# A change to a kernel

A Trainium2 kernel in raw Bass. Each change is traced through the code before it is run; then its result is given, and at the end why.

## The inputs

From the reference program:

~~~python
kernel_name = 'mk_conv_preact_d4_conv_nchw16_r4_758e38'
~~~

The reference program's inputs, by name, type and shape:

~~~text
x: float32 [8, 16, 128, 128]
L0_conv_weights: float32 [16, 16, 3, 3]
L0_conv_biases: float32 [16]
L2_conv_weight: float32 [16, 16, 3, 3]
L3_conv_K: float32 [3, 3, 16, 16]
~~~

## The kernel

This version passes the check below. Parts that the changes do not touch are left out, as marked.

~~~python
import concourse.bass as bass
import numpy as np
from concourse import mybir
from contextlib import ExitStack
B, C, H, W = 8, 16, 128, 128
G = 8
GC = C // G
EPS = 1e-5
TAPS = 3
WIN = 8
OUT_ROWS = WIN - TAPS + 1
NBLK = -(-H // OUT_ROWS)
LAST_ROW = H + 1 - WIN
OP = OUT_ROWS * C
FULL = (NBLK - 1) * OUT_ROWS
SPLIT_G = [(0, 4), (4, 4), (8, 4), (12, 4), (16, 4), (20, 2)]
NG = len(SPLIT_G)
# ... lines 18 to 61 left out
def at(per, b, n=0):
    return b * per + n
def wait(eng, sem, value):
    if isinstance(value, int) and value <= 0:
        return
    eng.wait_ge(sem, value)
# ... lines 68 to 71 left out
def build(nc, x, w0, b0, w2, w3, consts, y, rows_dram):
    x1_dram = nc.dram_tensor("x1_dram", (B, H, C, W), mybir.dt.float32, kind="Internal").ap()
    f32, f32r = mybir.dt.float32, mybir.dt.float32r
    ALU, ACT, AX = mybir.AluOpType, mybir.ActivationFunctionType, mybir.AxisListType
    ctx = ExitStack()
    with ctx:
# ... lines 78 to 81 left out
        def sem(name):
            return ctx.enter_context(nc.semaphore(name))
# ... lines 84 to 103 left out
        class Conv:
            def __init__(self, name, weights, stat, d=None):
# ... lines 106 to 118 left out
                self.s_win = sem(f"win_{name}_loaded")
                self.s_stat = sem(f"stat_{name}_ready")
# ... lines 121 to 123 left out
                self.s_fix = sem(f"win_{name}_fixed")
                self.s_w = sem(f"w_{name}_ready")
                self.s_dh = sem(f"dh_{name}_ready")
                self.s_dl = sem(f"dl_{name}_ready")
                self.s_acc = sem(f"acc_{name}_ready")
                self.s_out = sem(f"out_{name}_ready")
                self.s_chain = sem(f"chain_{name}")
        class Lodger:
            def __init__(self, name, own, win, d, out, w):
                self.name, self.base, self.stat = name, own.base, own.stat
                self.win, self.d, self.out, self.w, self.scaled = win.win, d.d, out.out, w.w, w.scaled
                self.col = sb(f"col_{name}", [128, 16])
                self.mv = sb(f"mv_{name}", [128, 2, 2])
                self.bn = sb(f"bn_{name}", [128, NBLK // 3 + 1, 6])
                self.s_win = own.s_win
                self.s_stat, self.s_sum, self.s_ve, self.s_sd = own.s_stat, own.s_sum, own.s_ve, own.s_sd
                self.s_fix, self.s_w, self.s_dh, self.s_dl = own.s_fix, own.s_w, own.s_dh, own.s_dl
                self.s_acc, self.s_out, self.s_chain = own.s_acc, own.s_out, own.s_chain
# ... lines 142 to 147 stand in the diff
        x2 = sb("x2", [H, C, W])
        DN = sb("DN", [H, C, W])
        DS = sb("DS", [H, C, W])
# ... lines 151 to 155 left out
        tC = sb("tC", [128, 6, G])
        pick = sb("pick", [128, 2, G])
# ... lines 158 to 173 left out
        s_x1st = sem("x1_stored")
        s_x1_pool = sem("x1_rows_0_loaded_by_pool")
        sB_bn, sB_sum, sB_ve, sB_sd = (sem(f"rows_B_{n}") for n in ("stat", "sum", "var", "sqrt"))
        sC_bn, sC_sum, sC_ve, sC_sd = (sem(f"rows_C_{n}") for n in ("stat", "sum", "var", "sqrt"))
# ... lines 178 to 194 left out
        s_x2 = sem("x2_ready")
        s_ycol = sem("y_column_ready")
        s_y = sem("y_stored")
# ... lines 198 to 203 stand in the diff
        ON_SP, ON_ACT, ON_POOL = 0, 1, 2
# ... lines 205 to 213 stand in the diff
        n_y = OUT_ROWS + 1
        n_x1st = NG + 1
        n_xd = WIN + 2
        def is_int(b, n):
            return isinstance(b, int) and b == n
# ... lines 219 to 233 stand in the diff
            elif c is cA2 or c is cA and is_int(b, 3):
                eng.wait_ge(cA.s_acc, NG * (b - 1))
            elif not (c is cA0 or c is cA and is_int(b, 1)):
                wait(eng, c.s_acc, at(NG, b))
# ... lines 238 to 242 left out
        def load_x_rows(sp, b):
            win = A_of(b).win
            sp.wait_ge(cA.s_dl, NG * (b - 1) if is_int(b, 2) or is_int(b, 3) else at(NG, b))
            done = s_x_2 if is_int(b, 2) else cA.s_win
            for r in range(WIN):
                sp.dma_start(win[C * r:C * (r + 1), 1:NBLK - 1, :],
                             by_row(x, b, window_row(1) + r, NBLK - 2)).then_inc(done, 16)
            for k in (0, NBLK - 1):
                h0 = window_row(k)
                lo, hi = max(h0, 0), min(h0 + WIN, H)
                sp.dma_start(win[(lo - h0) * C:(hi - h0) * C, k, :],
                             x[bass.ds(b, 1), :, lo:hi, :].rearrange("b c h w -> (b h) c w")).then_inc(done, 16)
        def load_x(eng, b, queue):
            win = A_of(b).win
            eng.wait_ge(s_zero, b + 1)
            for g in range(NG):
                k0, kn = SPLIT_G[g]
                for k in range(k0, k0 + kn):
                    if k % 3 == queue:
                        h0 = window_row(k)
                        lo, hi = max(h0, 0), min(h0 + WIN, H)
                        eng.dma_start(win[(lo - h0) * C:(hi - h0) * C, k, :],
                                      x[bass.ds(b, 1), :, lo:hi, :].rearrange("b c h w -> (b h) c w"))\
                            .then_inc((s_x01p if queue == ON_POOL else s_x01)[b][g], 16)
        def rows_from_windows(eng, g, queue):
            eng.wait_ge(cA.s_out, g + 1)
            k0, kn = SPLIT_G[g]
            out = cA0.out
            for k in range(k0, k0 + kn):
                if k % 3 == queue and k < NBLK - 1:
                    eng.dma_start(x1[OUT_ROWS * k:OUT_ROWS * (k + 1), :, :], out[:, k, :])\
                        .then_inc(s_x1_pool if queue == ON_POOL else s_x1, 16)
                elif k % 3 == queue:
                    first_row = FULL - (LAST_ROW + 1)
                    eng.dma_start(x1[FULL:H, :, :], out[first_row * C:OP, k, :]).then_inc(s_x1, 16)
        def store_x1(sp, b, g):
            sp.wait_ge(cA.s_out, at(NG, b, g + 1))
            k0, kn = SPLIT_G[g]
# ... lines 281 to 286 left out
            if g == NG - 1:
                first = FULL - (LAST_ROW + 1)
                sp.dma_start(x1_dram[bass.ds(b, 1), FULL:H, :, :].rearrange("b h c w -> (b h c) w"),
                             out[first * C:OP, NBLK - 1, :]).then_inc(s_x1st, 16)
        def load_x1(sp, b):
# ... lines 292 to 294 left out
            sp.wait_ge(s_x1st, at(16 * n_x1st, b))
# ... lines 296 to 306 left out
        def store_x2(sp, b, ch):
            sp.wait_ge(s_x2, at(NCHK, b, ch + 1))
            cs = slice(NMAT * ch, NMAT * (ch + 1))
            sp.dma_start(rows_dram[1:H + 1, cs, :], x2[:, cs, :]).then_inc(s_xs, 16)
        def store_x2_edges(sp, b):
            sp.wait_ge(s_x2, at(NCHK, b, NCHK))
            sp.dma_start(rows_dram[0:1, :, :], x2[H - 1:H, :, :]).then_inc(s_xs, 16)
            sp.dma_start(rows_dram[H + 1:H + 2, :, :], x2[0:1, :, :]).then_inc(s_xs, 16)
        def load_x2(sp, b, g):
            if g == 0:
                wait(sp, cC.s_dl, at(NG, b))
                if is_int(b, 0):
                    sp.wait_ge(cA.s_dl, 3 * NG)
                sp.wait_ge(s_xs, at(16 * n_xs, b, 16 * n_xs))
            k0, kn = SPLIT_G[g]
# ... lines 322 to 325 left out
            sp.dma_start(cC.win[:, k0:k0 + regular, :], windows(OUT_ROWS * k0, regular)).then_inc(cC.s_win, 16)
            if regular < kn:
                sp.dma_start(cC.win[:, NBLK - 1:NBLK, :], windows(LAST_ROW + 1, 1)).then_inc(cC.s_win, 16)
        def windows_from_windows(sp, b):
            sp.wait_ge(cC.s_out, at(NG, b, NG))
            wait(sp, cD.s_dl, at(NG, b))
            o, w, last = cC.out, cD.win, NBLK - 1
            above = window_row(last) - OUT_ROWS * (last - 1)
            below = OUT_ROWS * last - (LAST_ROW + 1)
            sp.dma_start(w[C:C + OP, :, :], o[:, :, :]).then_inc(cD.s_win, 16)
            sp.dma_start(w[0:C, 1:last, :], o[OP - C:OP, 0:last - 1, :]).then_inc(cD.s_win, 16)
            sp.dma_start(w[0:C, last, :], o[above * C:(above + 1) * C, last - 1, :]).then_inc(cD.s_win, 16)
            sp.dma_start(w[(WIN - 1) * C:, 0:last - 1, :], o[0:C, 1:last, :]).then_inc(cD.s_win, 16)
            sp.dma_start(w[(WIN - 1) * C:, last - 1, :], o[below * C:(below + 1) * C, last, :])\
                .then_inc(cD.s_win, 16)
# ... lines 341 to 348 stand in the diff
                a0, a1 = max(k0, 1), min(k1, last)
                sp.dma_start(w[0:C, a0:a1, :], o[OP - C:OP, a0 - 1:a1 - 1, :]).then_inc(s, 16)
                b1 = min(k1, last - 1)
                sp.dma_start(w[(WIN - 1) * C:, k0:b1, :], o[0:C, k0 + 1:b1 + 1, :]).then_inc(s, 16)
            above = window_row(last) - OUT_ROWS * (last - 1)
            below = OUT_ROWS * last - (LAST_ROW + 1)
            sp.dma_start(w[0:C, last, :], o[above * C:(above + 1) * C, last - 1, :]).then_inc(s_tail[-1], 16)
            sp.dma_start(w[(WIN - 1) * C:, last - 1, :], o[below * C:(below + 1) * C, last, :])\
                .then_inc(s_tail[-1], 16)
# ... lines 358 to 364 stand in the diff
            for r in range(OUT_ROWS):
# ... lines 366 to 384 stand in the diff
            if nxt:
                load_x1(sp, i + 1)
            if is_int(i, 1):
                store_x1(sp, 3, 3)
            if has_C:
# ... lines 390 to 398 left out
            if is_int(i, 0):
                for g in range(4):
                    store_x1(sp, 2, g)
            store_x2(sp, i, 0)
            store_x2(sp, i, 1)
# ... lines 404 to 410 stand in the diff
                store_x1(sp, i + 3, 0)
                store_x1(sp, i + 3, 1)
            if has_A and not is_int(i, 0):
# ... lines 414 to 432 left out
        class Chain:
            def __init__(self, eng, s, per, b, done=0):
                self.eng, self.s, self.per, self.b, self.n = eng, s, per, b, done
            def __call__(self, ins):
                self.n += 1
                ins.then_inc(self.s, 1)
                self.eng.wait_ge(self.s, at(self.per, self.b, self.n))
        MEAN, NEG, VE, SD, T1, T2, INV, OUTB, DEV, ADD, SPARE, PART, SUM = 0, 1, 2, 3, 4, 5, 6, 7, 8, 10, 12, 13, 14
        def col(c, j, n=1, rows=128):
            return c.col[0:rows, j:j + n]
# ... lines 443 to 448 left out
        def shares(dve, link, c, b, main, last):
            rows, j = (OP, 2) if is_D(c) else (128, 0)
            link(dve.tensor_tensor(col(c, PART, rows=rows), last, share[0:rows, j + 1:j + 2], ALU.mult))
            dve.scalar_tensor_tensor(col(c, SUM, rows=rows), main, share[0:rows, j:j + 1],
                                     col(c, PART, rows=rows), ALU.mult, ALU.add).then_inc(c.s_stat, 1)
        def win_stats_1(dve, c, b, *parts):
            last = NBLK // 3
            rows, src = (OP, C_of(b).out) if is_D(c) else (128, c.win)
            per = SPLIT_G[0][1]
            for part in parts:
                if c is cA2 and part == 0:
                    dve.wait_ge(s_x_2, 16 * n_xd)
                elif c is cA and not is_int(b, 1) and part == 0:
                    dve.wait_ge(cA.s_win, at(16 * n_xd, b, -2 * 16 * n_xd))
                for j in (range(3), range(3, 6), range(6, last))[part]:
                    if is_D(c):
                        dve.wait_ge(cC.s_out, at(NG, b, (3 * j + 2) // per + 1))
                    elif is_int(b, 0) or is_int(b, 1):
                        for g in range(3 * j // per, (3 * j + 2) // per + 1):
                            dve.wait_ge(s_x01[b][g], 16 * (SPLIT_G[g][1] - on_pool(*SPLIT_G[g])))
                            dve.wait_ge(s_x01p[b][g], 16 * on_pool(*SPLIT_G[g]))
                    dve.bn_stats(c.bn[0:rows, j, :], src[:, 3 * j:3 * j + 3, :])
                if part == 2:
                    link = Chain(dve, c.s_chain, NWIN, b)
                    link(dve.bn_stats(c.bn[0:rows, last, :], src[:, NBLK - 1, :]))
                    dve.memset(col(c, SPARE), 0.0)
                    dve.bn_aggr(c.mv[0:rows, 0, :], c.bn[0:rows, 0:last, :])
                    link(dve.bn_aggr(c.mv[0:rows, 1, :], c.bn[0:rows, last, :]))
                    shares(dve, link, c, b, c.mv[0:rows, 0, 0:1], c.mv[0:rows, 1, 0:1])
                    assert link.n == NWIN_1
        def win_stats_2(dve, c, b):
            link = Chain(dve, c.s_chain, NWIN, b, NWIN_1)
            rows = OP if is_D(c) else 128
# ... lines 482 to 492 left out
            elif is_D(c):
                dve.wait_ge(cD.s_win, at(16 * n_x3, b, 16 * n_x3))
            first = dve.tensor_scalar(c.win[:, 0, :], c.win[:, 0, :], edge_keep[:, 0:1], col(c, ADD),
                                      ALU.mult, ALU.add)
            if is_tail(c, b):
                first.then_inc(s_first, 1)
# ... lines 499 to 502 left out
            if is_tail(c, b):
                dve.wait_ge(s_first, 1)
                dve.memset(col(c, SPARE), 0.0).then_inc(c.s_fix, 1)
            else:
                last_window(dve, c).then_inc(c.s_fix, 1)
            assert link.n == NWIN_1 + NWIN_2
        def last_window(dve, c):
            return dve.tensor_scalar(c.win[:, NBLK - 1, :], c.win[:, NBLK - 1, :], edge_keep[:, 1:2],
                                     col(c, ADD + 1), ALU.mult, ALU.add)
        def win_stats_3(dve, c, b):
            dve.wait_ge(c.s_sum, at(2, b, 2))
            dve.tensor_scalar(col(c, VE), misc_ps[:, c.stat + 1:c.stat + 2], EPS, None, ALU.add)\
                .then_inc(c.s_ve, 1)
        def win_stats_4(dve, c, b):
            link = Chain(dve, c.s_chain, NWIN, b, NWIN_1 + NWIN_2)
            dve.wait_ge(c.s_sd, at(1, b, 1))
            newton(dve, link, col(c, INV), col(c, VE), col(c, SD), col(c, T1), col(c, T2))
# ... lines 520 to 526 stand in the diff
                .then_inc(c.s_w, 1)
        def low_parts(dve, c, b, g):
            k0, kn = SPLIT_G[g]
            dve.wait_ge(c.s_dh, at(NG, b, g + 1))
            dve.scalar_tensor_tensor(c.d[:, 1, k0:k0 + kn, 1:W + 1], c.win[:, k0:k0 + kn, :], col(c, MEAN),
                                     c.d[:, 0, k0:k0 + kn, 1:W + 1].bitcast(f32),
                                     ALU.subtract, ALU.subtract).then_inc(c.s_dl, 1)
        def low_parts_pool(pool, c, b, g):
            k0, kn = SPLIT_G[g]
            pool.wait_ge(c.s_dh, at(NG, b, g + 1))
            pool.tensor_tensor(c.d[:, 1, k0:k0 + kn, 1:W + 1], c.win[:, k0:k0 + kn, :],
                               c.d[:, 0, k0:k0 + kn, 1:W + 1].bitcast(f32), ALU.subtract).then_inc(c.s_dl, 1)
        def high_parts(act, c, b, g):
            k0, kn = SPLIT_G[g]
            if is_D(c):
                if isinstance(b, int) and b + 4 >= B:
                    act.wait_ge(cA.s_acc, NG * B)
                else:
                    act.wait_ge(cA.s_acc, at(NG, b + 4, g + 1))
            if is_tail(c, b) and g == 2:
                act.wait_ge(s_tail[1], 16 * n_tail[1])
            if is_tail(c, b) and g == 4:
                act.wait_ge(s_tail[2], 16 * n_tail[2])
            if is_tail(c, b) and g == 5:
# ... lines 551 to 561 stand in the diff
                ins = act.activation(c.win[:, k0:k0 + kn, :], c.win[:, k0:k0 + kn, :], ACT.Identity,
                                     bias=col(c, NEG))
            ins.then_inc(c.s_dh, 1)
        def win_mean(pe, c, b):
            rows = OP if is_D(c) else 128
            pe.wait_ge(c.s_stat, at(2, b, 1))
            pe.matmul(misc_ps[:, c.stat:c.stat + 1], same_group[0:rows, :], col(c, SUM, rows=rows),
                      start=True, stop=True).then_inc(c.s_sum, 1)
        def win_var(pe, c, b):
            rows = OP if is_D(c) else 128
            pe.wait_ge(c.s_stat, at(2, b, 2))
            pe.matmul(misc_ps[:, c.stat + 1:c.stat + 2], same_group[0:rows, :], col(c, SUM, rows=rows),
                      start=True, stop=True).then_inc(c.s_sum, 1)
# ... lines 575 to 580 left out
        def row_stats_2(dve, link, st, dev, s_bn, s_sum, at_col, t, b):
# ... lines 582 to 592 left out
            dve.tensor_tensor(sq, sq, halves[:, :, 2], ALU.add).then_inc(s_bn, 1)
        def row_stats_3(dve, link, s_sum, s_ve, at_col, t, b):
# ... lines 595 to 598 left out
            dve.tensor_scalar(t[:, 2, :], t[:, 4, :], EPS, None, ALU.add).then_inc(s_ve, 1)
# ... lines 600 to 615 left out
        def row_mean_C(pe, b):
            row_mean(pe, stC, sC_bn, sC_sum, M_ROWC, b)
        def row_var_C(pe, b):
            row_var(pe, devC, sC_bn, sC_sum, M_ROWC, b)
        def conv_before(c, b):
# ... lines 621 to 627 stand in the diff
            if g == 0:
                pe.wait_ge(c.s_w, at(1, b, 1))
            pe.wait_ge(c.s_dl, at(NG, b, g + 1))
            if is_C(c):
                pe.wait_ge(s_pad, at(NG, b, g + 1))
            if g >= 2:
                pe.wait_ge(c.s_out, at(NG, b, g - 1))
            elif conv_before(c, b) is not None:
                other, image = conv_before(c, b)
                pe.wait_ge(other.s_out, at(NG, image, NG - 1 + g))
            n = 0
            for dx in range(TAPS):
                for wp, dp in ((0, 0), (0, 1), (1, 0)):
                    ins = pe.matmul(conv_ps[g % 2][0:OP, 0:kn, :], c.w[:, wp, dx * OP:(dx + 1) * OP],
                                    c.d[:, dp, k0:k0 + kn, dx:dx + W], start=n == 0, stop=n == 8)
                    n += 1
            ins.then_inc(c.s_acc, 1)
        def conv_out(act, c, b, g):
            k0, kn = SPLIT_G[g]
            act.wait_ge(c.s_acc, at(NG, b, g + 1))
            if g == 0:
                if c is cA2:
                    act.wait_ge(s_x1, x1_moved(1))
                    act.wait_ge(s_x1_pool, 16 * n_x1_pool)
                elif c is cA and not is_int(b, 1):
# ... lines 653 to 659 stand in the diff
                if c is cD:
                    wait(act, s_y, at(16 * n_y, b))
            wn = W - 1 if is_D(c) else W
            act.activation(c.out[:, k0:k0 + kn, 0:wn], conv_ps[g % 2][0:OP, 0:kn, 0:wn], ACT.Identity,
                           bias=col(c, OUTB, rows=OP)).then_inc(c.s_out, 1)
        def copy_column(pool, out, in_):
            p, *n = out.shape
            ones = ones_all[0:p, 0:int(np.prod(n))]
            if len(n) == 3:
                ones = ones.rearrange("p (a k o) -> p a k o", a=n[0], o=1)
            else:
                ones = ones.unsqueeze(2)
# ... lines 672 to 679 stand in the diff
            return SEGS * r + j + 1
        per_z = SEGS * ROUNDS
        per_zh = (STEPS - 1) * ROUNDS
        KEEP_Q = (3, 4, 5, 6, 7, 8)
        def groups_at(part, *slots, first=0):
            return {q: (part, first + n) for n, q in enumerate(slots)}
        D_SLOTS, C_SLOTS, A_SLOTS = (1, 2, 3, 5, 6, 7), (9, 10, 11, 13, 14, 15), (17, 18, 19, 21, 22, 23)
        FILL = {
            "start": {**groups_at("A2", 4, 6, 8, 10, 12, 14), **groups_at("A", 17, 19, 21, 23)},
# ... lines 689 to 697 stand in the diff
        def filler(i, q):
            part, g = FILL[kind_of(i)].get(q, (None, None))
            if part is None:
                return None
            b = {"D": i - 2, "C": i - 1, "A": i + 3, "A2": 2, "A3": 3}[part]
            return {"D": cD, "C": cC, "A": cA, "A2": cA2, "A3": cA}[part], b, g
        def pe_slot(pe, b, q):
            s, r, j = place(q)
            ch = 2 * r + s
            if j == 0:
                pe.wait_ge(s_DS, at(NCHK, b, ch + 1))
                wait(pe, s_x2, at(NCHK, b, ch - 1 if r else s - 1))
# ... lines 710 to 732 left out
        def pe_norm_T(pe, b, ch, out=None):
            pe.wait_ge(s_DN, at(NCHK, b, ch + 1))
            if out is None:
                out = spare_ps
                wait(pe, s_Ta, at(NCHK, b, ch))
# ... lines 738 to 752 left out
        def pe_cycle(pe, i, has_D, has_C, has_A, nxt, load):
            for q in range(SLOTS):
# ... lines 755 to 771 left out
                if has_A and q == 14:
                    win_var(pe, cA, i + 3)
                if nxt and q == 16:
                    pe_norm_T(pe, i + 1, 3)
                if nxt and q == 19:
# ... lines 777 to 802 stand in the diff
        def win_sqrt(act, c, b):
            act_sqrt(act, c.s_ve, c.s_sd, col(c, SD), col(c, VE), b)
# ... lines 805 to 816 left out
        def act_cycle(act, i, has_D, has_C, has_A, nxt, load):
            for q in range(SLOTS):
# ... lines 819 to 828 left out
                if is_int(i, 0) and q == 2:
                    win_sqrt(act, cA2, 2)
                if is_int(i, 0) and q in (1, 2, 3, 5, 7, 9):
                    high_parts(act, cA2, 2, (1, 2, 3, 5, 7, 9).index(q))
                if has_A and q == 14:
# ... lines 834 to 865 stand in the diff
        def dve_slot(dve, b, q):
            s, r, j = place(q)
            if j < STEPS - 1:
                dve.wait_ge(s_zh[s], at(per_zh, b, (STEPS - 1) * r + j + 1))
                dve.scalar_tensor_tensor(zl[s][:, :, :], z[s][:, :, :], ROOT[j], zh[s][:, :, :].bitcast(f32),
                                         ALU.mult, ALU.subtract).then_inc(s_zl[s], 1)
# ... lines 872 to 903 left out
        def dve_x2_scale(dve, b):
            if not is_int(b, 0):
                dve.wait_ge(s_x2, at(NCHK, b))
            dve.wait_ge(s_chainB, at(NROW_B, b, NROW_B))
            dve.tensor_scalar(sx[:, :], tB[:, 4, :], -float(2 ** STEPS), None, ALU.mult)
        def dve_rows_C_mean(dve, b):
# ... lines 910 to 925 stand in the diff
            row_stats_2(dve, link, stB, devB, sB_bn, sB_sum, M_ROWB, tB, b)
            return link
# ... lines 928 to 933 left out
        def stationary(dve, c, dy):
# ... lines 935 to 937 left out
            dve.tensor_tensor(
# ... lines 939 to 941 left out
                ALU.mult).then_inc(s_toep, 1)
            dve.wait_ge(s_toep, n)
            if dy:
                dve.tensor_tensor(base, base, tmp, ALU.add).then_inc(s_toep, 1)
                dve.wait_ge(s_toep, n + 1)
        def dve_cycle(dve, i, has_D, has_C, has_A, nxt, load):
            for q in range(SLOTS):
# ... lines 949 to 1007 left out
                if has_A and q == 15:
                    win_stats_4(dve, cA, i + 3)
                    win_weights(dve, cA, i + 3)
                if nxt and q == 17:
                    dve_abs(dve, i + 1, 3)
# ... lines 1013 to 1034 stand in the diff
                    dve.wait_ge(s_x2, at(NCHK, i, NCHK))
        def dve_end(dve):
# ... lines 1037 to 1059 stand in the diff
            if not is_int(b, 0):
                pool.wait_ge(s_z[ch % 2], at(per_z, b - 1, n_z(ch // 2, 0)))
            gs = slice(ch * NMAT // GC, (ch + 1) * NMAT // GC)
# ... lines 1063 to 1067 left out
        def pool_DS(pool, b, ch):
# ... lines 1069 to 1071 left out
            pool.tensor_tensor(DS[:, cs, :], DN[:, cs, :], scl[:, 1, cs].unsqueeze(2).broadcast_to([128, NMAT, 128]),
                               ALU.mult).then_inc(s_DS, 1)
        def pool_pads(pool, b, *groups):
            for g in groups:
                k0, kn = SPLIT_G[g]
                pool.wait_ge(cC.s_dl, at(NG, b, g + 1))
                d = cC.d[:, :, k0:k0 + kn, :]
                copy_column(pool, d[:, :, :, 0:1], d[:, :, :, W:W + 1].bitcast(f32))
                copy_column(pool, d[:, :, :, W + 1:W + 2], d[:, :, :, 1:2].bitcast(f32)).then_inc(s_pad, 1)
        def pool_cycle(pool, i, has_D, has_C, has_A, nxt, load):
# ... lines 1082 to 1102 left out
                pool_DN(pool, i + 1, 3)
            if has_C:
                pool_pads(pool, i - 1, 5)
# ... lines 1106 to 1112 stand in the diff
                low_parts_pool(pool, cA, i + 3, 3)
                low_parts_pool(pool, cA, i + 3, 4)
            if nxt:
                pool_DS(pool, i + 1, 0)
                pool_DS(pool, i + 1, 1)
            if has_A:
                low_parts_pool(pool, cA, i + 3, 5)
# ... lines 1120 to 1126 stand in the diff
            cycle(eng, 0, False, False, True, True, True)
            cycle(eng, 1, False, True, True, True, True)
            with eng.Fori(2, B - 4) as i:
                cycle(eng, i, True, True, True, True, True)
            cycle(eng, B - 4, True, True, True, True, False)
# ... lines 1132 to 1134 left out
        def load_taps(sp, c):
            sp.dma_start(c.compact[:, :, :, :].rearrange("p y x c -> p (y x c)"),
                         bass.AP(tensor=c.weights.tensor, offset=c.weights.offset,
                                 ap=[[0, WIN], [TAPS * TAPS * C, C], [1, TAPS * TAPS * C]]))\
                .then_inc(s_wld if c is cA else s_wrest, 16)
        @block.sync
        def _(sp):
# ... lines 1142 to 1146 left out
            sp.dma_start(bias[:, :], bass.AP(tensor=b0.tensor, offset=b0.offset,
                                             ap=[[0, OUT_ROWS], [1, C], [1, 1]])).then_inc(s_wrest, 16)
            load_x(sp, 1, ON_SP)
            load_x_rows(sp, 2)
            for g in range(NG):
                rows_from_windows(sp, g, ON_SP)
            load_x_rows(sp, 3)
            for g in range(NG):
                store_x1(sp, 1, g)
# ... lines 1156 to 1166 stand in the diff
        def _(pool):
            load_x(pool, 0, ON_POOL)
            pool.memset(ones_mean[:, :], 1.0 / (GC * W)).then_inc(s_init, 1)
            pool.memset(ones_var[:, :], 1.0 / (GC * H * W)).then_inc(s_init, 1)
            pool.memset(ones_all[:, :], 1.0).then_inc(s_init, 1)
            for c in (cA, cA0):
                pool.memset(c.d[:, :, :, 0:1].bitcast(f32), 0.0).then_inc(s_init, 1)
                pool.memset(c.d[:, :, :, W + 1:W + 2].bitcast(f32), 0.0).then_inc(s_init, 1)
            load_x(pool, 1, ON_POOL)
            for g in range(NG):
                rows_from_windows(pool, g, ON_POOL)
            for ch in range(NCHK):
                pool_DN(pool, 0, ch)
# ... lines 1180 to 1191 stand in the diff
            load_x(act, 1, ON_ACT)
            win_sqrt(act, cA0, 0)
            for g in range(NG):
                high_parts(act, cA0, 0, g)
# ... lines 1196 to 1227 left out
        def _(dve):
            for c in (cA0, cA, cD):
                dve.memset(c.win[:, 0, :], 0.0)
                dve.memset(c.win[:, NBLK - 1, :], 0.0).then_inc(s_zero, 1)
# ... lines 1232 to 1296 left out
~~~

## The check

Each version is built for the chip and then run in the instruction-level simulator with its race detector on. The run must end, and the outputs must be finite and agree with the reference within bounds. A version can fail by a data race, a semaphore race, a deadlock, NaN or inf, wrong values, a read of memory that it has not written, or a refusal by the build. The simulator fills memory that was never written with NaN and refuses most reads of bytes that still belong to an earlier tile.

## Change 1, to the kernel above

~~~diff
--- before.py
+++ after.py
@@ -142,6 +142,8 @@
         cA, cC = Conv("A", w0, M_A), Conv("C", w2, None)
         cD = Conv("D", w3, M_D, cA.d)
         cA0, cA2 = Lodger("A0", cA, cC, cC, cC, cC), Lodger("A2", cA, cC, cC, cC, cC)
+        cC7 = Lodger("C7", cC, cC, cC, cA, cC)
+        cD7 = Lodger("D7", cD, cA, cA, cC, cA)
         s_pad = sem("pad_C_ready")
         bias = sb("bias", [OP, 1])
         x1 = sb("x1", [H, C, W])
@@ -198,6 +200,7 @@
         s_yrow = sem("y_last_row_stored")
         s_y_sp = sem("last_y_stored_by_sp")
         s_y_pool = sem("y_stored_by_pool")
+        s_y_act = sem("last_y_stored_by_act")
         s_first, s_last = sem("first_window_fixed"), sem("last_window_fixed")
         s_tail = [sem(f"last_win_D{p}_loaded") for p in range(3)]
         block = ctx.enter_context(nc.Block())
@@ -205,9 +208,6 @@
         def on_pool(k0, kn):
             return sum(k % 3 == ON_POOL for k in range(k0, k0 + kn))
         n_x1_pool = on_pool(0, NBLK)
-        SP_Y, POOL_Y = (0, 2, 4, 5), (1, 3)
-        def windows_of(groups):
-            return sum(SPLIT_G[g][1] for g in groups)
         n_xs = NCHK + 2
         n_x2 = NG + 1
         n_x3 = 5
@@ -219,15 +219,15 @@
         def A_of(b):
             return cA0 if is_int(b, 0) else cA2 if is_int(b, 2) else cA
         def C_of(b):
-            return cC
+            return cC7 if is_int(b, B - 1) else cC
         def D_of(b):
-            return cD
+            return cD7 if is_int(b, B - 1) else cD
         def is_A(c):
             return c in (cA, cA0, cA2)
         def is_C(c):
-            return c is cC
+            return c in (cC, cC7)
         def is_D(c):
-            return c is cD
+            return c in (cD, cD7)
         def conv_done(eng, c, b):
             if is_int(b, 0) and is_C(c):
                 eng.wait_ge(cA.s_acc, 3 * NG)
@@ -341,8 +341,8 @@
         TAIL = [(k0, k1, min(k1 // SPLIT_G[0][1] + 1, NG)) for k0, k1 in ((0, 9), (9, 18), (18, NBLK))]
         n_tail = [3, 3, 5]
         def windows_from_windows_last(sp):
-            o, w, last = cC.out, cD.win, NBLK - 1
-            sp.wait_ge(cD.s_dl, NG * (B - 1))
+            o, w, last = cC7.out, cD7.win, NBLK - 1
+            sp.wait_ge(cA.s_dl, NG * B)
             for (k0, k1, groups), s in zip(TAIL, s_tail):
                 sp.wait_ge(cC.s_out, at(NG, B - 1, groups))
                 sp.dma_start(w[C:C + OP, k0:k1, :], o[:, k0:k1, :]).then_inc(s, 16)
@@ -358,7 +358,7 @@
         def y_rows(b, lo, hi):
             return y[bass.ds(b, 1), :, lo:hi, :].rearrange("b c h w -> (b h) c w")
         def store_y_last_row(sp, b):
-            sp.dma_start(y_rows(b, H - 1, H), cC.out[OP - C:OP, NBLK - 1, :]).then_inc(s_yrow, 16)
+            sp.dma_start(y_rows(b, H - 1, H), C_of(b).out[OP - C:OP, NBLK - 1, :]).then_inc(s_yrow, 16)
         def store_y_rows(sp, b):
             sp.wait_ge(cD.s_out, at(NG, b, NG))
             sp.wait_ge(s_ycol, at(1, b, 1))
@@ -366,19 +366,18 @@
                 sp.dma_start(by_row(y, b, r, NBLK - 1), cD.out[C * r:C * (r + 1), 0:NBLK - 1, :]).then_inc(s_y, 16)
             first = FULL - (LAST_ROW + 1)
             sp.dma_start(y_rows(b, FULL, H - 1), cD.out[first * C:OP - C, NBLK - 1, :]).then_inc(s_y, 16)
-        def store_y(sp, b, groups, done):
-            def rows(lo, hi):
-                return y_rows(b, lo, hi)
-            wait(sp, s_ycol, at(1, b, 1))
-            for g in groups:
-                k0, kn = SPLIT_G[g]
-                wait(sp, cD.s_out, at(NG, b, g + 1))
-                for k in reversed(range(k0, k0 + kn)):
-                    if k < NBLK - 1:
-                        sp.dma_start(rows(OUT_ROWS * k, OUT_ROWS * (k + 1)), cD.out[:, k, :]).then_inc(done, 16)
-                    else:
-                        first = FULL - (LAST_ROW + 1)
-                        sp.dma_start(rows(FULL, H - 1), cD.out[first * C:OP - C, k, :]).then_inc(done, 16)
+        def store_y(eng, b, g, queue, done):
+            if g == 0:
+                eng.wait_ge(s_ycol, b + 1)
+            eng.wait_ge(cD.s_out, at(NG, b, g + 1))
+            k0, kn = SPLIT_G[g]
+            out = D_of(b).out
+            for k in range(k0, k0 + kn):
+                if k % 3 == queue and k < NBLK - 1:
+                    eng.dma_start(y_rows(b, OUT_ROWS * k, OUT_ROWS * (k + 1)), out[:, k, :]).then_inc(done, 16)
+                elif k % 3 == queue:
+                    first = FULL - (LAST_ROW + 1)
+                    eng.dma_start(y_rows(b, FULL, H - 1), out[first * C:OP - C, k, :]).then_inc(done, 16)
         def sp_cycle(sp, i, has_D, has_C, has_A, nxt, load):
             if is_int(i, 0):
                 keep_x1(sp, i)
@@ -404,7 +403,7 @@
             if is_int(i, 0):
                 store_x1(sp, 2, 4)
                 store_x1(sp, 2, 5)
-            if has_C and not (is_int(i, B - 1) and LAST_C < NG):
+            if has_C and not is_int(i, B - 1):
                 windows_from_windows(sp, i - 1)
                 store_y_last_row(sp, i - 1)
             if has_A:
@@ -520,7 +519,10 @@
         def win_weights(dve, c, b):
             conv_weights(dve, Chain(dve, c.s_chain, NWIN, b, NWIN - 2), c, b, col(c, INV))
         def conv_weights(dve, link, c, b, inv):
-            conv_done(dve, c, b)
+            if c is cD7:
+                dve.wait_ge(cA.s_acc, NG * B)
+            else:
+                conv_done(dve, c, b)
             link(dve.scalar_tensor_tensor(c.scaled[:, :], c.base[:, :], inv, residual, ALU.mult, ALU.add))
             link(dve.tensor_copy(c.w[:, 0, :], c.scaled[:, :]))
             dve.tensor_tensor(c.w[:, 1, :], c.scaled[:, :], c.w[:, 0, :].bitcast(f32), ALU.subtract)\
@@ -551,11 +553,14 @@
                 act.wait_ge(s_last, 1)
             if g == 0:
                 act.wait_ge(c.s_fix, at(1, b, 1))
-                conv_done(act, c, b)
+                if c is not cD7:
+                    conv_done(act, c, b)
                 if c is cA:
                     wait(act, cD.s_acc, at(NG, b, -4 * NG))
                 if is_C(c):
                     act.wait_ge(c.s_win, at(16 * n_x2, b, 16 * n_x2))
+            if c is cD7:
+                act.wait_ge(cD.s_acc, at(NG, b, g + 1 - NG))
             ins = act.activation(c.d[:, 0, k0:k0 + kn, 1:W + 1], c.win[:, k0:k0 + kn, :], ACT.Identity,
                                  bias=col(c, NEG))
             if low_by_pool(c, b):
@@ -621,7 +626,13 @@
             if is_A(c):
                 return None if is_int(b, 0) else (cC, b - 4) if not isinstance(b, int) or b >= 4 else (cA, b - 1)
             if is_C(c):
+                if is_int(b, B - 1):
+                    return cC, b - 1
                 return (cA, 3) if is_int(b, 0) else (cD, b - 1)
+            if is_int(b, B - 2):
+                return cC, b + 1
+            if is_int(b, B - 1):
+                return cD, b - 1
             return (cA, b + 4) if not isinstance(b, int) or b + 4 < B else (cC, b)
         def conv_group(pe, c, b, g):
             k0, kn = SPLIT_G[g]
@@ -653,7 +664,9 @@
                     act.wait_ge(s_x1st, at(16 * n_x1st, b, -16 * n_x1st))
                 if is_C(c) and is_int(b, 0):
                     act.wait_ge(s_x1st, 16 * n_x1st * 2)
-                if c is cC:
+                if c is cC7:
+                    act.wait_ge(s_x1st, 16 * n_x1st * (B - 1))
+                if c is cC or c is cD7:
                     wait(act, cD.s_win, at(16 * n_x3, b))
                     wait(act, s_ycol, at(1, b))
                     wait(act, s_yrow, at(16, b))
@@ -672,8 +685,13 @@
             return pool.tensor_tensor(out, in_, ones, ALU.mult)
         def y_column(pool, i):
             pool.wait_ge(cC.s_out, at(NG, i, NG))
-            wait(pool, s_y, at(16 * n_y, i))
-            copy_column(pool, cD.out[:, :, W - 1:W], cC.out[:, :, W - 1:W]).then_inc(s_ycol, 1)
+            if is_int(i, B - 1):
+                pool.wait_ge(cD.s_stat, 2 * i - 1)
+                pool.wait_ge(cD.s_win, 16 * n_x3 * i)
+                pool.wait_ge(s_yrow, 16 * i)
+            else:
+                wait(pool, s_y, at(16 * n_y, i))
+            copy_column(pool, D_of(i).out[:, :, W - 1:W], C_of(i).out[:, :, W - 1:W]).then_inc(s_ycol, 1)
         def place(q):
             return q % 2, q // (2 * SEGS), (q // 2) % SEGS
         def n_z(r, j):
@@ -689,9 +707,9 @@
             "second": {**groups_at("A3", 2, 5, first=4), **groups_at("C", *C_SLOTS), **groups_at("A", *A_SLOTS)},
             "full": {**groups_at("D", *D_SLOTS), **groups_at("C", *C_SLOTS), **groups_at("A", *A_SLOTS)},
             "late": {**groups_at("D", *D_SLOTS), **groups_at("C", 9, 11, 13, 15, 17, 19)},
-            "last": {**groups_at("D", *D_SLOTS), **groups_at("C", 9, 11, 13, 15, 17, 19)},
+            "last": {**groups_at("D", 1, 3, 5, 7, 10, 13), **groups_at("C", 16, 20)},
         }
-        LAST_C = NG
+        LAST_C = 2
         def kind_of(i):
             return {0: "start", 1: "second", B - 3: "late", B - 2: "late", B - 1: "last"}.get(i, "full") \
                 if isinstance(i, int) else "full"
@@ -777,26 +795,34 @@
                     pe_norm_sums(pe, i + 1)
                 if nxt and q == 20:
                     pe_norm_spread(pe, i + 1)
-                if has_C and q == 22:
+                if has_C and not is_int(i, B - 1) and q == 22:
                     win_mean(pe, cD, i - 1)
-                if has_C and q == 23:
+                if has_C and not is_int(i, B - 1) and q == 23:
                     win_var(pe, cD, i - 1)
                 pe_slot(pe, i, q)
                 pe_filler(pe, i, q)
         def pe_end(pe):
             i = B - 1
+            for g in range(LAST_C, NG):
+                conv_group(pe, cC, i - 1, g)
+                if g == LAST_C:
+                    row_mean_C(pe, i)
+                if g == LAST_C + 1:
+                    row_var_C(pe, i)
+            for g in range(NG):
+                conv_group(pe, cC7, i, g)
+                if g == 0:
+                    win_mean(pe, cD, i - 1)
+                if g == 3:
+                    win_var(pe, cD, i - 1)
             for g in range(NG):
                 conv_group(pe, cD, i - 1, g)
                 if g == 0:
-                    row_mean_C(pe, i)
-                if g == 1:
-                    row_var_C(pe, i)
-            for g in range(NG):
-                conv_group(pe, cC, i, g)
-            win_mean(pe, cD, i)
-            win_var(pe, cD, i)
-            for g in range(NG):
-                conv_group(pe, cD, i, g)
+                    win_mean(pe, cD7, i)
+                if g == 2:
+                    win_var(pe, cD7, i)
+            for g in range(NG):
+                conv_group(pe, cD7, i, g)
         def act_sqrt(act, s_ve, s_sd, out, in_, b):
             act.wait_ge(s_ve, at(1, b, 1))
             act.activation(out, in_, ACT.Sqrt).then_inc(s_sd, 1)
@@ -834,32 +860,52 @@
                     win_sqrt(act, cA, i + 3)
                 if nxt and q == 17:
                     act_sqrt(act, sB_ve, sB_sd, tB[:, 3, :], tB[:, 2, :], i + 1)
-                if has_C and q == 22:
+                if has_C and not is_int(i, B - 1) and q == 22:
                     high_parts(act, cD, i - 1, 0)
-                if has_C and q == 23:
+                if has_C and not is_int(i, B - 1) and q == 23:
                     win_sqrt(act, cD, i - 1)
                     high_parts(act, cD, i - 1, 1)
         def act_end(act):
             i = B - 1
-            conv_out(act, cD, i - 1, 0)
+            for g in range(LAST_C, NG):
+                conv_out(act, cC, i - 1, g)
+                if g == LAST_C + 1:
+                    act_sqrt(act, sC_ve, sC_sd, tC[:, 3, :], tC[:, 2, :], i)
+            for g in range(3):
+                high_parts(act, cC7, i, g)
+            conv_out(act, cC7, i, 0)
+            high_parts(act, cC7, i, 3)
+            conv_out(act, cC7, i, 1)
+            high_parts(act, cC7, i, 4)
+            high_parts(act, cC7, i, 5)
+            conv_out(act, cC7, i, 2)
+            high_parts(act, cD, i - 1, 0)
+            conv_out(act, cC7, i, 3)
+            win_sqrt(act, cD, i - 1)
+            high_parts(act, cD, i - 1, 1)
+            conv_out(act, cC7, i, 4)
             high_parts(act, cD, i - 1, 2)
             high_parts(act, cD, i - 1, 3)
-            conv_out(act, cD, i - 1, 1)
+            conv_out(act, cC7, i, 5)
             high_parts(act, cD, i - 1, 4)
             high_parts(act, cD, i - 1, 5)
-            act_sqrt(act, sC_ve, sC_sd, tC[:, 3, :], tC[:, 2, :], i)
+            conv_out(act, cD, i - 1, 0)
+            conv_out(act, cD, i - 1, 1)
+            high_parts(act, cD7, i, 0)
+            high_parts(act, cD7, i, 1)
             conv_out(act, cD, i - 1, 2)
-            for g in range(3, NG):
-                conv_out(act, cD, i - 1, g)
-                high_parts(act, cC, i, 2 * g - 6)
-                high_parts(act, cC, i, 2 * g - 5)
-            for g in range(NG):
-                conv_out(act, cC, i, g)
-            win_sqrt(act, cD, i)
-            for g in range(NG):
-                high_parts(act, cD, i, g)
-            for g in range(NG):
-                conv_out(act, cD, i, g)
+            win_sqrt(act, cD7, i)
+            high_parts(act, cD7, i, 2)
+            conv_out(act, cD, i - 1, 3)
+            high_parts(act, cD7, i, 3)
+            conv_out(act, cD, i - 1, 4)
+            high_parts(act, cD7, i, 4)
+            conv_out(act, cD, i - 1, 5)
+            high_parts(act, cD7, i, 5)
+            for g in range(NG):
+                conv_out(act, cD7, i, g)
+                store_y(act, i, g, ON_ACT, s_y_act)
+            act.wait_ge(s_y_act, 16 * sum(k % 3 == ON_ACT for k in range(NBLK)))
         NROW_B = NROW + 1
         perN = 3
         perRC = NROW + 7
@@ -910,16 +956,17 @@
             link = Chain(dve, s_chainC, perRC, b)
             row_stats_2(dve, link, stC, devC, sC_bn, sC_sum, M_ROWC, tC, b)
             link(dve.tensor_tensor(pick[:, 0, :], tC[:, 0, :], onehot, ALU.mult))
-            link(dve.tensor_reduce(col(cC, MEAN), pick[:, 0, :], AX.X, ALU.add))
-            dve.tensor_scalar(col(cC, NEG), col(cC, MEAN), -1.0, None, ALU.mult).then_inc(cC.s_fix, 1)
-            link(dve.tensor_copy(col(cC, OUTB), col(cC, MEAN)))
+            c = C_of(b)
+            link(dve.tensor_reduce(col(c, MEAN), pick[:, 0, :], AX.X, ALU.add))
+            dve.tensor_scalar(col(c, NEG), col(c, MEAN), -1.0, None, ALU.mult).then_inc(c.s_fix, 1)
+            link(dve.tensor_copy(col(c, OUTB), col(c, MEAN)))
             return link
         def dve_rows_C_scale(dve, link, b):
             row_stats_4(dve, link, sC_sd, tC, b)
             link(dve.tensor_tensor(pick[:, 1, :], tC[:, 1, :], onehot, ALU.mult))
-            link(dve.tensor_reduce(col(cC, INV), pick[:, 1, :], AX.X, ALU.add))
+            link(dve.tensor_reduce(col(C_of(b), INV), pick[:, 1, :], AX.X, ALU.add))
         def dve_rows_C_weights(dve, link, b):
-            conv_weights(dve, link, cC, b, col(cC, INV))
+            conv_weights(dve, link, C_of(b), b, col(C_of(b), INV))
             assert link.n == perRC, link.n
         def dve_rows_B_mean(dve, b):
             link = Chain(dve, s_chainB, NROW_B, b)
@@ -1013,22 +1060,22 @@
                     dve_rows_B_end(dve, link_B, i + 1)
                 if nxt and q == 18:
                     dve_norm_top(dve, i + 1)
-                if has_C and q == 18:
+                if has_C and not is_int(i, B - 1) and q == 18:
                     win_stats_1(dve, cD, i - 1, 0)
                 if nxt and q == 19:
                     dve_norm_scale(dve, i + 1)
-                if has_C and q == 19:
+                if has_C and not is_int(i, B - 1) and q == 19:
                     win_stats_1(dve, cD, i - 1, 1)
-                if has_C and q == 20:
+                if has_C and not is_int(i, B - 1) and q == 20:
                     win_stats_1(dve, cD, i - 1, 2)
                 if q == 20:
                     dve.wait_ge(s_x2, at(NCHK, i, 2))
                     row_stats_1(dve, x2, stC, sC_bn, 0)
-                if has_C and q == 21:
+                if has_C and not is_int(i, B - 1) and q == 21:
                     win_stats_2(dve, cD, i - 1)
-                if has_C and q == 22:
+                if has_C and not is_int(i, B - 1) and q == 22:
                     win_stats_3(dve, cD, i - 1)
-                if has_C and q == 23:
+                if has_C and not is_int(i, B - 1) and q == 23:
                     win_stats_4(dve, cD, i - 1)
                     win_weights(dve, cD, i - 1)
                 if q == 23:
@@ -1037,23 +1084,31 @@
             i = B - 1
             row_stats_1(dve, x2, stC, sC_bn, 1)
             link_C = dve_rows_C_mean(dve, i)
+            win_stats_1(dve, cD, i - 1, 0)
             row_stats_3(dve, link_C, sC_sum, sC_ve, M_ROWC, tC, i)
             dve_rows_C_scale(dve, link_C, i)
+            win_stats_1(dve, cD, i - 1, 1)
             dve_rows_C_weights(dve, link_C, i)
-            for g in range(NG):
-                low_parts(dve, cC, i, g)
-            win_stats_1(dve, cD, i, 0, 1, 2)
-            win_stats_2(dve, cD, i)
-            win_stats_3(dve, cD, i)
-            win_stats_4(dve, cD, i)
-            win_weights(dve, cD, i)
+            win_stats_1(dve, cD, i - 1, 2)
+            for g in range(NG):
+                low_parts(dve, cC7, i, g)
+            win_stats_2(dve, cD, i - 1)
+            win_stats_1(dve, cD7, i, 0)
+            win_stats_3(dve, cD, i - 1)
+            win_stats_4(dve, cD, i - 1)
+            win_weights(dve, cD, i - 1)
+            win_stats_1(dve, cD7, i, 1, 2)
+            win_stats_2(dve, cD7, i)
+            win_stats_3(dve, cD7, i)
+            win_stats_4(dve, cD7, i)
+            win_weights(dve, cD7, i)
             for g in range(NG):
                 if g == 4:
                     dve.wait_ge(s_tail[2], 16 * n_tail[2])
-                    last_window(dve, cD).then_inc(s_last, 1)
+                    last_window(dve, cD7).then_inc(s_last, 1)
                 if g == 5:
                     dve.wait_ge(s_last, 1)
-                low_parts(dve, cD, i, g)
+                low_parts(dve, cD7, i, g)
         def pool_DN(pool, b, ch):
             if ch == 0:
                 pool.wait_ge(sB_bn, at(2, b, 2))
@@ -1106,7 +1161,7 @@
             if has_A:
                 low_parts_pool(pool, cA, i + 3, 0)
                 low_parts_pool(pool, cA, i + 3, 1)
-            if has_C:
+            if has_C and not is_int(i, B - 1):
                 y_column(pool, i - 1)
             if has_A:
                 low_parts_pool(pool, cA, i + 3, 2)
@@ -1120,7 +1175,7 @@
             if nxt:
                 pool_DS(pool, i + 1, 2)
                 pool_DS(pool, i + 1, 3)
-            if has_C:
+            if has_C and not is_int(i, B - 1):
                 low_parts_pool(pool, cD, i - 1, 0)
                 low_parts_pool(pool, cD, i - 1, 1)
         def cycles(eng, cycle):
@@ -1156,11 +1211,14 @@
             cycles(sp, sp_cycle)
             for g in range(NG):
                 load_x2(sp, B - 1, g)
-            store_y_rows(sp, B - 2)
+            windows_from_windows(sp, B - 2)
+            store_y_last_row(sp, B - 2)
             windows_from_windows_last(sp)
             store_y_last_row(sp, B - 1)
-            store_y(sp, B - 1, SP_Y, s_y_sp)
-            sp.wait_ge(s_y_sp, 16 * windows_of(SP_Y))
+            store_y_rows(sp, B - 2)
+            for g in range(NG):
+                store_y(sp, B - 1, g, ON_SP, s_y_sp)
+            sp.wait_ge(s_y_sp, 16 * sum(k % 3 == ON_SP for k in range(NBLK)))
             sp.wait_ge(s_y, 16 * n_y * (B - 1))
             sp.wait_ge(s_yrow, 16 * B)
         @block.gpsimd
@@ -1180,12 +1238,14 @@
             for ch in range(NCHK):
                 pool_DS(pool, 0, ch)
             cycles(pool, pool_cycle)
-            for g in range(2, NG):
+            y_column(pool, B - 2)
+            pool_pads(pool, B - 1, 0, 1, 2, 3, 4, 5)
+            for g in range(NG):
                 low_parts_pool(pool, cD, B - 2, g)
-            pool_pads(pool, B - 1, 0, 1, 2, 3, 4, 5)
             y_column(pool, B - 1)
-            store_y(pool, B - 1, POOL_Y, s_y_pool)
-            pool.wait_ge(s_y_pool, 16 * windows_of(POOL_Y))
+            for g in range(NG):
+                store_y(pool, B - 1, g, ON_POOL, s_y_pool)
+            pool.wait_ge(s_y_pool, 16 * on_pool(0, NBLK))
         @block.scalar
         def _(act):
             load_x(act, 0, ON_ACT)
~~~

### Trace

1. The hunks in order.
 - Allocation: `cC7` (win, d, w of C; out = `cA.out`) and `cD7` (win, d, w of A; out = `cC.out`), each sharing its owner's semaphores.
 - `s_y_act` is added and the `SP_Y`/`POOL_Y` helpers go.
 - `C_of`, `D_of`, `is_C`, `is_D` admit the lodgers at image 7.
 - The tail windows go from `cC7.out` to `cD7.win` after `cA.s_dl` reaches 48. `store_y_last_row` uses `C_of(b).out`.
 - `store_y` now takes k % 3 per queue. SP cycle 7 drops the D6 windows.
 - `conv_weights`, `high_parts`, `conv_before`, `conv_out` and `y_column` get image-7 waits.
 - "last" filler: D5 spread out, two C6 groups, `LAST_C = 2`.
 - `pe_end`, `act_end`, `dve_end` and the tails of SP and Pool are reordered to C6, C7, D6, D7.

2. Bytes of `cA.d`. `cD.d` and `cD7.d` are both `cA.d`. Could D7's high parts overwrite D6 operands? `act.wait_ge(cD.s_acc, at(NG, b, g + 1 - NG))` gives 42+g+1-6 = 37 at g=0, 39 at g=2 and 42 at g=5: exactly D6's group g. Low parts follow `s_dh`. Closed.

3. `cA.win` and `cA.w` for D7. SP waits `cA.s_dl, NG * B` = 48 before the tail DMAs, so A7's windows are consumed. The weights wait `cA.s_acc, NG * B`. The rows the DMAs skip (top of window 0, bottom of window 21) hold finite A data, which the `edge_keep` tensor_scalar replaces. Closed.

4. `cA.out` for C7. `act.wait_ge(s_x1st, 16 * n_x1st * (B - 1))` = 16*7*7 = 784 covers images 1 to 7. Readers of C7 (`win_stats_1`, the tail, `y_column`, the last row) all go through `C_of` or `cC7`. Closed.

5. Deadlock over the end programs.
 - PE runs C6 group 2, then row mean. Group 3 needs `cC.s_out` 38, supplied by the cycle's drains, whose exact slots are left out.
 - DVE `win_stats_1(cD,6,0)` needs s_out 36+8//4+1 = 39, that is ACT's drain of group 2. `row_stats_3` needs row var, after group 3. ACT's sqrt sits after drain 3. Part 1 needs 41, part 2 needs 42, both reachable.
 - C7: ACT does highs 0–2, drain 0, high 3, drain 1, highs 4–5, drain 2. DVE does all six lows, then `win_stats_2(cD,6)`. PE's `win_var` at g=3 waits `cD.s_stat` 14 from that call. High D6 group 0 needs s_fix from it, which needs only the mean sum after C7 group 0. No cycle.
 - D6: `win_mean(cD7)` needs s_stat 15, after s_out 48, and ACT's drain of C7 group 5 precedes the D6 drains. `win_var` at g=2 needs 16. ACT's `win_sqrt(cD7)` follows D6 drain 2, whose matmul precedes `win_var`. D7 highs wait only D6 convs. Closed on the printed lines; the `is_tail` and `low_by_pool` definitions are left out.

6. Convolution PSUM. C7 groups 0 and 1 wait `cC.s_out` 36+5+g = 41, 42. D6 waits (cC,7): 47, 48. D7 waits (cD,6): 41, 42 of `cD.s_out`. Each names the previous user of its alternating bank. The statistics columns are rewritten only after s_stat 13, 14, 15 and 16, each incremented behind DVE's previous read. Closed.

7. `cC.out` for D7. Its earlier readers are DVE statistics of C6, five window DMAs, the column copy and the image-6 last-row DMA. `y_column(7)` waits `cD.s_stat` 13, `cD.s_win` 16*5*7 = 560 and `s_yrow` 112. D7's drain waits `cD.s_win` 560, `s_ycol` 7 and `s_yrow` 112. Every reader is named, so the data question rests on whether each count means what it seems to mean.

8. `cD.s_win` at 560: image 7 uses `s_tail`, so only seven images of five DMAs increment it, and 560 is the total. `s_ycol` is raised by Pool alone. Both closed.

9. `s_yrow` at 112. SP now has `store_y_last_row(sp, B - 2)`, `windows_from_windows_last(sp)`, `store_y_last_row(sp, B - 1)`. Both stores do `.then_inc(s_yrow, 16)`. Can the second be in flight while someone waits for 112? Before the change, C7's drain began with `if c is cC:` ... `wait(act, s_yrow, at(16, b))`, that is 112, and the image-7 store followed SP's wait for C7's `s_out` 48. So the seventh store had landed before the eighth was issued.

10. Now `if c is cC or c is cD7:` leaves `cC7` out. What SP waits for between the two stores is `cA.s_dl` 48 and `cC.s_out` 42+3, 42+5 and 42+6 (TAIL groups 9//4+1 = 3, 18//4+1 = 5, and 22//4+1 = 6). Tracing back from 48: C7 drains wait `s_acc` and `s_x1st`; C7 highs wait `cC.s_win`, `s_fix`, weights and pads; ACT's interleaved D6 highs wait `cD.s_fix`, hence `cD.s_win`, which counts the window DMAs and not the last-row store. The pads follow `y_column(6)`, which waits `cC.s_out` and `s_y`. The printed `s_yrow` waits are in `conv_out` for cC or cD7, in `y_column(7)` and at SP's end; none of them precedes the eighth store.

11. Could the order of one SP queue supply this? The Trainium skill's DMA page says completion is not FIFO per issuing engine, and that two DMAs in flight sharing one semaphore can satisfy a threshold before the first has landed. With 96 from images 0–5, the value 112 can be made of, say, 10 increments of image 6 and 6 of image 7. Pool's `pool.wait_ge(s_yrow, 16 * i)` and ACT's wait at D7's drain are then met by different increments. The store of image 6 may still be reading `cC.out[OP - C:OP, 21, :]` while column W-1 or D7's output is written there.

12. Does some timing order close it? Pool reaches its wait after D6's low parts, normally long after the image-6 store, but elapsed time is not a dependency. The kernel elsewhere separates such cases: `s_tail` has one semaphore per part, `s_x_2` is apart from `cA.s_win`, and `s_x1st` is waited by the A drain before the next image stores. `s_yrow` lost the corresponding wait. The suspicion stands.

13. Remaining output stores. Queues 0, 1, 2 partition all 22 windows by k % 3: SP k=0,3,..,21 (8), ACT 7, Pool 7. Each has its own semaphore and total. Window 21 is on SP with rows FULL to H-1, and the last row is stored separately. ACT's g=0 store waits `s_ycol` 8 from Pool, whose predecessors are already done. Closed.

14. Weighing. Deadlock, weights, windows and PSUM close on the printed waits. The one unclosed place is `s_yrow`: the threshold 112 is waited by Pool and ACT while SP may already have issued the store that carries it to 128. The missing order holds on every schedule, although the wrong bytes themselves appear only on some. The forecast is a semaphore race reported at the `s_yrow` wait; the data race on `cC.out` is only its consequence.

Verdict before the run: it fails with a semaphore race (chance of passing: 20 in 100).

### Result

The version failed with a semaphore race.

~~~text
SemaphoreRace: SP (I-669) increments semaphore 203:y_last_row_stored from 112 to 128 and is not ordered after Pool (I-1175)'s wait for it >= 112, which can be met by SP (I-653) (incremented it to 112) and also by this update: on hardware the wait may pass after either.
~~~

## Trying a fix

Steps 9 to 11 found this: SP's I-653 raises `s_yrow` to 112, and I-669 to 128 without waiting, so Pool's I-1175 may count either. The same slip is on `cD.s_dl`: DVE's D7 lows are not ordered after Pool's 40 to 42, which PE awaits.

~~~diff
--- before.py
+++ after.py
@@ -1103,4 +1103,5 @@
             win_stats_4(dve, cD7, i)
             win_weights(dve, cD7, i)
+            dve.wait_ge(cD.s_dl, NG * (B - 1))
             for g in range(NG):
                 if g == 4:
@@ -1215,4 +1216,5 @@
             store_y_last_row(sp, B - 2)
             windows_from_windows_last(sp)
+            sp.wait_ge(s_yrow, 16 * (B - 1))
             store_y_last_row(sp, B - 1)
             store_y_rows(sp, B - 2)
~~~

SP's wait for 112 puts the increment to 128 after all seven counted stores, which covers the waits of Pool and ACT. DVE's wait for 42 puts its D7 increments after Pool's D6 ones. Neither wait closes a cycle: the seventh store is already issued, and Pool's D6 lows need only D6 highs, which ACT issues before any D7 work. Totals and space stay unchanged. The remaining risk is another hidden race in the left-out lines. Chance of passing: 72 in 100.

The patched version passed the check.

The run confirms that the two waits together pass the check; neither was tested alone, and nothing ran on a chip. Both add real order, so this is a cure. It gives up overlap: image 7's last-row store waits for image 6's, and DVE's D7 lows wait for Pool's D6 lows. A separate semaphore for either image-7 update could do instead. "need only D6 highs" is false: Pool's program order also puts `y_column` and `pool_pads` first.

## Why change 1 failed

For a wait for at least a count, another increment is safe when it is ordered after the wait, or after the increments that the wait counted. This comes from how the race detector judges. The added SP wait supplies the second order for `s_yrow`, and DVE's wait supplies it for `cD.s_dl`. Before the change, image 7's C drain waited for the seventh store, and all D6 convolutions preceded C7's.

A chip could be harmed (not run). The Trainium skill's DMA page says two DMAs in flight on one semaphore can satisfy a threshold before the first lands. `y_column` could then overwrite column W-1 of `cC.out` while image 6's last-row store still reads it.

The trace in hindsight. The forecast was right. Steps 9 to 11 decided it. Step 10's "none of them precedes the eighth store" is false: the C6 drain's wait precedes it, but at 96; no wait for 112 does. That step's "weights and pads" are waited by PE in `conv_group`, not by the C7 highs.

Step 14's "The one unclosed place is `s_yrow`" is false. `cD.s_dl` is raised by Pool for D6 (37 to 42) and by DVE for D7. DVE starts after `win_sqrt(act, cD7, i)`, which follows D6 drain 2, so Pool's lows 3 to 5 may be outstanding when PE waits for 40. The patched version's `dve.wait_ge(cD.s_dl, NG * (B - 1))`, 42, removes this likely second race, which no run showed alone. Step 2's "Closed" checked only `cD.s_acc` and `s_dh`, not who raises `cD.s_dl`.

Step 5 leaned on left-out slots and definitions, and two of its claims with "only" are false: D6's `s_fix` also needs `cD.s_win`, and D7 highs also wait for `s_fix`, and for `cA.s_acc`. Neither makes a cycle, and the patched version, which keeps these waits, ran to its end.

To carry over. When a change reorders an epilogue so that two images' updates of one counting semaphore come closer, check for each threshold wait that the next image's increment is ordered after it or after the increments it counts, whether the increments come from two DMAs or two engines.
